# Decoder layer: gated running-sum attention, cross-attention and a top-two expert mixture

A Trainium2 kernel in raw Bass, and a series of changes to it. Each change is traced through the code, then its result is given.

Five engine programs run side by side in one block and are ordered only by named semaphores. The first part projects the input by a four-tap convolution, forms running sums on the vector engine, and normalizes into `x1`. A loop over eight pairs of sequences then does cross-attention: the tensor engine computes scores in banks 0 to 2, weights and sums in banks 3 to 7, and each result is turned into columns of `x2T`, with `a_x2T` counting the copies. The last part routes every token to two of eight experts, splits weights and activations into high and low halves held in two slots, and adds expert outputs into `acc` under `m_l2` and `m_acc`. Two normalizations, with `x2` and the `beta` row added between them, give the output.

## The inputs

The reference program's inputs, by name, type and shape:

~~~text
x: float32 [16, 56, 128]
ctx_768: float32 [16, 1500, 96]
L0_attn_in_proj_w: float32 [128, 288]
L0_attn_conv_w: float32 [4, 1, 288]
L0_attn_conv_b: float32 [288]
L0_attn_theta: float32 [1, 1, 32, 4, 4]
L0_attn_decay_slopes: float32 [28]
L0_attn_anchor_slopes: float32 [4]
L0_attn_score_scale: float32 [32]
L0_attn_deriv_logits: float32 [3]
L0_attn_norm_scale: float32 [32]
L0_attn_W_re: float32 [16, 4]
L0_attn_W_im: float32 [16, 4]
L0_attn_out_proj_w: float32 [128, 128]
L0_xattn_Wq: float32 [128, 128]
L0_xattn_bq: float32 [128]
L0_xattn_Wk: float32 [96, 128]
L0_xattn_bk: float32 [128]
L0_xattn_Wv: float32 [96, 128]
L0_xattn_bv: float32 [128]
L0_ffn_Wr: float32 [8, 128]
L0_ffn_br: float32 [8]
L0_ffn_W1: float32 [8, 512, 128]
L0_ffn_b1: float32 [8, 512]
L0_ffn_W2: float32 [8, 128, 512]
L0_ffn_b2: float32 [8, 128]
L0_ffn_gamma: float32 [128]
L0_ffn_beta: float32 [128]
~~~

## The kernel

This version passes the check below. Parts that the changes do not touch are left out, as marked.

~~~python
from contextlib import ExitStack
from math import log, pi, sqrt
import numpy as np
import concourse.bass as bass
from concourse import mybir
ALU = mybir.AluOpType
ACT = mybir.ActivationFunctionType
AX = mybir.AxisListType
F32 = mybir.dt.float32
F16 = mybir.dt.float16
U32 = mybir.dt.uint32
B, L, D = 16, 56, 128
K, H, M = 32, 4, 4
TAPS = 4
SK, DC = 1500, 96
E, F = 8, 512
T = B * L
HALVES = 2
HB = B // HALVES
HW = HB * L
PAIRS = B // 2
PT = 2 * L
PPH = PAIRS // HALVES
GAP = 64
GT = GAP + L
KP, KC = 125, 12
SN = 500
SB = SK // SN
FC = F // 128
HT = 128
WS = 16.0
MAGIC = 1.5 * 2.0 ** 23
LN_EPS = 1e-5
V_DOWN = 20
FIRST = [("w_in", 3 * D), ("conv_b", 3)]
SMALL = [("theta", M), ("slope", 1), ("dist", L), ("score_scale", 1), ("deriv", 3), ("norm_scale", 2 * M),
# ... lines 37 to 39 left out
def places(names):
    at, n = {}, 0
    for name, width in names:
        at[name] = (n, n + width)
        n += width
    return at, n
class Own:
    def __init__(self, eng, sem):
        self.eng, self.sem, self.base, self.n = eng, sem, 0, 0
    def turn(self, base):
        self.base, self.n = base, 0
    def mark(self, ins):
        ins.then_inc(self.sem, 1)
        self.n += 1
        return self.base + self.n
    def need(self, value):
        self.eng.wait_ge(self.sem, value)
def decoder_kernel(nc, x_T, x_tok, ctx, ctx_T, first, conv_w, small, w_1, w_2, out):
    with ExitStack() as stack:
        def sb(name, shape, dt=F32):
            return stack.enter_context(nc.sbuf_tensor(name, shape, dt))
        def sem(name):
            return stack.enter_context(nc.semaphore(name))
        bank = stack.enter_context(nc.psum_tensor("bank", [128, 8, 512], F32))
# ... lines 64 to 67 left out
        convw_sb = sb("convw_sb", [128, TAPS, 3 * D])
        def par(name, rows=128):
            a, b = at1[name] if name in at1 else at2[name]
            return (first_sb if name in at1 else small_sb)[0:rows, a:b]
# ... lines 72 to 124 left out
        w2h = sb("w2h", [128, 2, FC, D], F16)
        w2l = sb("w2l", [128, 2, FC, D], F16)
        hid = pc[:]
        nh = 2 * FC * PAIRS * HT
        hh = terms[:, 0:nh // 2].bitcast(F16).rearrange("p (s f j t) -> p s f j t", s=2, f=FC, j=PAIRS)
        hl = sums[:, 0:nh // 2].bitcast(F16).rearrange("p (s f j t) -> p s f j t", s=2, f=FC, j=PAIRS)
        x2b = sb("x2b", [PT, PAIRS, D])
        carrier = sb("carrier", [128, 1])
        b1_now = sb("b1_now", [128, 2, FC])
        logit = sb("logit", [PT, PAIRS, E])
        top = sb("top", [PT, PAIRS, 8])
        topi = sb("topi", [PT, PAIRS, 8], U32)
        topf = sb("topf", [PT, PAIRS, 2])
        tsm = sb("tsm", [PT, 6, PAIRS])
        rw = sb("rw", [PT, PAIRS, E])
        rws = sb("rws", [PT, PAIRS, E])
        rwT = sb("rwT", [E, T])
        acc = xtok
        s_in = sem("first_params_loaded")
        s_cw = sem("conv_weights_loaded")
        s_xT = sem("x_transposed_loaded")
        s_par = sem("small_params_loaded")
        s_xtok = sem("x_tokens_loaded")
        s_ctx = [sem(f"ctx_loaded_{s}") for s in range(2)]
# ... lines 149 to 184 left out
        a_et, a_pv, a_u = sem("turned_read"), sem("context_sum_done"), sem("context_sum_read")
        a_ut, a_utsb, a_r = sem("context_sum_turned"), sem("context_sum_turned_read"), sem("values_done")
        a_res, a_rstd, a_x2 = sem("attended_stats_ready"), sem("attend_rstd_ready"), sem("x2_ready")
        a_x2t, a_x2T, a_x2s = sem("x2_turned"), sem("x2T_ready"), sem("x2_split")
        m_wl = sem("expert_weights_split")
        m_log, m_logit, m_e = sem("logits_done"), sem("routing_dve"), sem("routing_exp")
        m_rw, m_rt, m_rwT = (sem("router_weights_ready"), sem("router_weights_turned"),
                              sem("router_weights_T_ready"))
        m_l1, m_relu, m_hl = sem("hidden_done"), sem("relu_done"), sem("hidden_split")
        m_b1, m_x2b = sem("b1_ready"), sem("x2_plus_beta_ready")
        m_l2, m_acc = sem("expert_out_done"), sem("expert_out_added")
        m_pad = sem("hidden_pads_set")
        mo_v = sem("vector_experts_own")
        f_var, f_rstd, f_out = sem("final_variance_ready"), sem("final_rstd_ready"), sem("final_ready")
        s_store = sem("stored")
        block = stack.enter_context(nc.Block())
        Y_BANK, SS_BANK, O_BANK, T_BANK = (6, 0), (7, 1), (2, 3), (5, 4)
        C_EPS, C_HALFPI, C_FACTOR, C_ONE = range(4)
        @block.sync
        def _(sp_):
            sp_.dma_start(first_sb[:], first).then_inc(s_in, 16)
            sp_.dma_start(convw_sb[:].rearrange("p k n -> p (k n)"), conv_w.partition_broadcast(128)).then_inc(s_cw, 16)
            sp_.wait_ge(s_zero, 1)
            sp_.dma_start(xpad[:, :, TAPS - 1:], x_T.rearrange("p (b l) -> p b l", b=B)).then_inc(s_xT, 16)
            sp_.dma_start(small_sb[:], small).then_inc(s_par, 16)
            sp_.dma_start(xtok[:], x_tok.rearrange("(i p) d -> p i d", p=PT)).then_inc(s_xtok, 16)
            def ctx_pair(i, s):
                for j in range(2):
                    sp_.dma_start(ctxT_slot[0:DC, s, j, :], ctx_T[2 * i + j]).then_inc(s_ctxT[s], 16)
            def ctx_rows(i, s):
                for j in range(2):
                    sp_.dma_start(ctx_slot[:, s, j, :, 0:DC],
                                  ctx[2 * i + j]).then_inc(s_ctx[s], 16)
            def load_w(which, e, s):
                src = (w_1, w_2)[which][e]
                sp_.dma_start(w_raw[:, s, which, :], src).then_inc(s_w[2 * which + s], 16)
            for s in range(2):
                ctx_pair(s, s)
                ctx_rows(s, s)
            for s in range(2):
                load_w(0, s, s)
                load_w(1, s, s)
            with sp_.Fori(0, PAIRS // 2 - 1) as t:
                for s in range(2):
                    sp_.wait_ge(a_s, 2 * t + s + 1)
                    ctx_pair(2 * t + s + 2, s)
                    sp_.wait_ge(a_pv, 2 * t + s + 1)
                    ctx_rows(2 * t + s + 2, s)
            with sp_.Fori(0, E // 2 - 1) as t:
                for s in range(2):
                    for which in range(2):
                        sp_.wait_ge(m_wl, 4 * t + 2 * s + 1 + which)
                        load_w(which, 2 * t + s + 2, s)
            for half in range(HALVES):
                w = slice(half * PPH, (half + 1) * PPH)
                sp_.wait_ge(f_out, half + 1)
                sp_.dma_start(out.rearrange("(i p) d -> p i d", p=PT)[:, w, :], x1[:, w, :]).then_inc(s_store, 16)
            sp_.wait_ge(s_store, 16 * HALVES)
        @block.tensor
        def _(pe):
            def project(c):
                for g in range(3):
                    for k in range(TAPS):
                        mm = pe.matmul(bank[:, 3 * c + g, 0:HW], w_conv[:, k, g * D:(g + 1) * D],
                                       xpad[:, HB * c:HB * (c + 1), k:k + L], start=(k == 0), stop=(k == TAPS - 1))
                    mm.then_inc(s_z, 1)
            pe.wait_ge(s_xT, 16)
            pe.wait_ge(s_convw, 1)
            project(0)
            project(1)
            for c in range(HALVES):
                pe.wait_ge(s_blk, 1)
                for n in range(2):
# ... lines 258 to 260 left out
                    for m in range(M):
                        j = n * M + m
                        mm = pe.matmul(bank[:, Y_BANK[c], 0:HW], w_blk[:, j, :], sums[:, j * HW:(j + 1) * HW],
                                       start=(j == 0), stop=(j == 2 * M - 1))
                mm.then_inc(s_y, 1)
                for n in range(2):
                    pe.wait_ge(s_sq, 2 * c + 1 + n)
                    for m in range(M):
                        j = n * M + m
                        mm = pe.matmul(bank[:, SS_BANK[c], 0:HW], par("group_mask"),
                                       squares[:, j * HW:(j + 1) * HW], start=(j == 0), stop=(j == 2 * M - 1))
                mm.then_inc(s_ss, 1)
            for c in range(HALVES):
                pe.wait_ge(s_yg, c + 1)
                for j in range(PPH):
                    mm = pe.matmul(bank[0:PT, O_BANK[c], j * D:(j + 1) * D], y_gated[:, c, j * PT:(j + 1) * PT],
                                   par("w_out"), start=True, stop=True)
                mm.then_inc(s_o, 1)
            for c in range(HALVES):
                pe.wait_ge(s_x1, c + 1)
                for j in range(PPH):
                    mm = pe.transpose(bank[:, T_BANK[c], j * PT:(j + 1) * PT], x1[:, c * PPH + j, :],
                                      ident[0:PT, 0:PT])
                mm.then_inc(s_x1t, 1)
            def query(i):
                pe.matmul(bank[:, 7, 0:PT], par("w_q"), x1T[:, bass.ds(i * PT, PT)],
                          start=True, stop=True).then_inc(a_q, 1)
            def query_keys(i):
                pe.wait_ge(a_qsb, i + 1)
                pe.matmul(bank[0:DC + 1, 7, 128:128 + PT], par("w_k"), q_sb[:], start=True, stop=True).then_inc(a_qk, 1)
            def scores(i, s, turn):
                pe.wait_ge(a_qksb, i + 1)
                pe.wait_ge(s_ctxT[s], turn)
                for j, rows in ((0, GAP), (1, L)):
                    for n in range(SB):
                        mm = pe.matmul(bank[j * GAP:j * GAP + rows, n, 0:SN], qk_sb[:, j * L:j * L + rows],
                                       ctxT_slot[:, s, j, n * SN:(n + 1) * SN], start=True, stop=True)
                mm.then_inc(a_s, 1)
            def turn_weights(i):
                pe.wait_ge(a_exp, i + 1)
                for c in range(KC):
                    mm = pe.transpose(bank[0:KP, 3 + c // 4, (c % 4) * GT:(c % 4 + 1) * GT],
                                      exp_sb[:, c * KP:(c + 1) * KP], ident[0:GT, 0:GT])
                    if c % 4 == 3:
                        mm.then_inc(a_t, 1)
            def context_sum(i, s, turn, after_first):
                pe.wait_ge(a_et, 3 * i + 3)
                pe.wait_ge(s_ctx[s], turn)
                if after_first:
                    pe.wait_ge(a_res, i)
                for j, rows in ((0, GAP), (1, L)):
                    for c in range(KC):
                        mm = pe.matmul(bank[j * GAP:j * GAP + rows, 6, 0:DC + 1],
                                       expT_sb[:, c, j * GAP:j * GAP + rows], ctx_slot[:, s, j, c, :],
                                       start=(c == 0), stop=(c == KC - 1))
                mm.then_inc(a_pv, 1)
            def turn_sum(i):
                pe.wait_ge(a_u, i + 1)
                pe.transpose(bank[0:DC + 1, 7, 256:256 + GT], u_sb[:], ident[0:GT, 0:GT]).then_inc(a_ut, 1)
            def values(i):
                pe.wait_ge(a_utsb, i + 1)
                pe.matmul(bank[0:PT, 6, 128:128 + D + 1], uT_sb[:], w_v[:], start=True, stop=True).then_inc(a_r, 1)
            def turn_x2(i):
                pe.wait_ge(a_x2, i + 1)
                pe.transpose(bank[:, 7, 384:384 + PT], x2_now[:], ident[0:PT, 0:PT]).then_inc(a_x2t, 1)
            def attend_turn(i, s, ctx_now, ctxT_next, first=False, last=False):
                if not first:
                    context_sum(i - 1, 1 - s, ctx_now, True)
                if not first:
                    pe.wait_ge(a_x2T, i)
                if not last:
                    query(i + 1)
                turn_weights(i)
                if not first:
                    if not last:
                        pe.wait_ge(a_qsb, i + 2)
                    turn_sum(i - 1)
                if not last:
                    if not first:
                        pe.wait_ge(a_utsb, i)
                    query_keys(i + 1)
                if not first:
                    values(i - 1)
                if not last:
                    scores(i + 1, 1 - s, ctxT_next)
                if not first:
                    turn_x2(i - 1)
# ... lines 348 to 352 left out
            attend_turn(0, 0, None, 32, first=True)
            with pe.Fori(0, PAIRS // 2 - 1) as t:
                attend_turn(2 * t + 1, 1, 32 * t + 32, 32 * t + 64)
                attend_turn(2 * t + 2, 0, 32 * t + 32, 32 * t + 64)
            attend_turn(PAIRS - 1, 1, 16 * PAIRS, None, last=True)
            context_sum(PAIRS - 1, 1, 16 * PAIRS, True)
            pe.wait_ge(a_x2T, PAIRS)
            turn_sum(PAIRS - 1)
            values(PAIRS - 1)
            turn_x2(PAIRS - 1)
            def hidden(e, s, first=False):
                pe.wait_ge(m_wl, 2 * e + 1)
                for f in range(FC):
                    fs = slice(f * 128, (f + 1) * 128)
                    if not (first and f < 2):
                        pe.wait_ge(m_relu, 8 * e + 2 * f - 2)
                    for n, (w, x) in enumerate(((w1h, x2h), (w1h, x2l), (w1l, x2h))):
                        for c in range(HALVES):
                            mm = pe.matmul(bank[:, 2 * (f % 2) + c, 0:HW], w[:, s, fs],
                                           x[:, c * HW:(c + 1) * HW], start=(n == 0), stop=(n == 2))
                            if n == 2:
                                mm.then_inc(m_l1, 1)
            def outs(e, s):
                pe.wait_ge(m_wl, 2 * e + 2)
                pe.wait_ge(m_hl, 8 * e + 8)
                for half in range(HALVES):
                    pe.wait_ge(m_acc, 2 * e + 1 + half)
                    for j in range(PPH):
                        for f in range(FC):
                            for n, (h_, w_) in enumerate(((hh, w2h), (hh, w2l), (hl, w2h))):
                                mm = pe.matmul(bank[:, 4 + 2 * s + half, j * D:(j + 1) * D],
                                               h_[:, s, f, half * PPH + j, :], w_[:, s, f, :],
                                               start=(f == 0 and n == 0), stop=(f == FC - 1 and n == 2))
                    mm.then_inc(m_l2, 1)
            pe.wait_ge(a_x2T, PAIRS + 1)
            for i in range(PAIRS):
                mm = pe.matmul(bank[0:PT, 4, i * E:(i + 1) * E], x2T[:, i * PT:(i + 1) * PT], par("w_r"),
                               start=True, stop=True)
            mm.then_inc(m_log, 1)
            pe.wait_ge(a_x2s, 2 * PAIRS)
            hidden(0, 0, first=True)
            pe.wait_ge(m_rw, 1)
            for i in range(PAIRS):
                mm = pe.transpose(bank[0:E, 4 + i // PPH, (i % PPH) * PT:(i % PPH + 1) * PT], rw[:, i, :],
                                  ident[0:PT, 0:PT])
            mm.then_inc(m_rt, 1)
            pe.wait_ge(m_rwT, 1)
            for i in range(PAIRS):
                mm = pe.matmul(bank[0:PT, 6 + i // PPH, (i % PPH) * D:(i % PPH + 1) * D],
                               rwT[:, i * PT:(i + 1) * PT], par("b_2", E), start=True, stop=True)
            mm.then_inc(m_l2, 2)
            pe.wait_ge(m_pad, 2)
            with pe.Fori(0, E // 2 - 1) as t:
                for s in range(2):
                    hidden(2 * t + s + 1, 1 - s)
                    outs(2 * t + s, s)
            hidden(E - 1, 1)
            outs(E - 2, 0)
            outs(E - 1, 1)
        @block.scalar
        def _(act):
            own = Own(act, own_a)
            act.preload_act_table_set("natural_log_exp_and_others")
            act.wait_ge(s_sd, 1)
            nc.scalar.activation(sp[:, 1:2], sp[:, 0:1], ACT.Exp, scale=-1.0).then_inc(s_sp, 1)
            nc.scalar.activation(dsm[:, 4:7], dsm[:, 0:3], ACT.Exp).then_inc(s_sp, 1)
            act.wait_ge(s_sp, 1)
            act.wait_ge(s_cst, 1)
            nc.scalar.activation(sp[:, 2:3], sp[:, 1:2], ACT.Ln, bias=cst[:, C_ONE:C_ONE + 1]).then_inc(s_sp, 1)
            act.wait_ge(s_sd, 2)
            nc.scalar.activation(time_w[:], par("dist"), ACT.Exp, scale=sp[:, 3:4]).then_inc(s_sp, 1)
            act.wait_ge(s_in, 16)
            for c in range(HALVES):
                act.wait_ge(s_z, 3 * c + 1)
                nc.scalar.activation(xv[:, c, :], bank[:, 3 * c, 0:HW], ACT.Identity,
                                     bias=par("conv_b")[:, 0:1]).then_inc(s_zact, 1)
                act.wait_ge(s_z, 3 * c + 2)
                gr = own.mark(nc.scalar.activation(xg[:, c, :], bank[:, 3 * c + 1, 0:HW], ACT.Identity,
                                                   bias=par("conv_b")[:, 1:2]))
                act.wait_ge(s_z, 3 * c + 3)
                act.wait_ge(s_sd, 3)
                nc.scalar.activation(sc[:, c, :], bank[:, 3 * c + 2, 0:HW], ACT.Identity, bias=sbias[:],
                                     scale=par("score_scale")).then_inc(s_zact, 2)
                own.need(gr)
                nc.scalar.activation(gate[:, c, :], xg[:, c, :], ACT.Tanh, scale=0.5).then_inc(s_gate, 1)
                act.wait_ge(s_score, c + 1)
                nc.scalar.activation(sc[:, c, :], sc[:, c, :], ACT.Exp).then_inc(s_p, 1)
            def sines(c):
                act.wait_ge(s_phase, c + 1)
                if c:
                    act.wait_ge(s_sum, 3 * c - 2)
                a = own.mark(nc.scalar.activation(pc[:], ph[:], ACT.Abs))
                own.need(a)
                nc.scalar.activation(pc[:], pc[:], ACT.Sin, scale=-1.0,
                                     bias=cst[:, C_HALFPI:C_HALFPI + 1]).then_inc(s_trig, 1)
                nc.scalar.activation(ph[:], ph[:], ACT.Sin).then_inc(s_trig, 1)
            def square(c):
                for n in range(2):
                    act.wait_ge(s_sum, 3 * c + 1 + n)
                    if c:
                        act.wait_ge(s_ss, c)
                    w = slice(n * M * HW, (n + 1) * M * HW)
                    nc.scalar.activation(squares[:, w], sums[:, w], ACT.Square).then_inc(s_sq, 1)
            def factor(c):
                act.wait_ge(s_v, c + 1)
                a = own.mark(nc.scalar.activation(sc[:, c, :], sc[:, c, :], ACT.Ln, scale=2.0 ** -V_DOWN))
                own.need(a)
                nc.scalar.activation(sc[:, c, :], sc[:, c, :], ACT.Exp, scale=-0.5,
                                     bias=cst[:, C_FACTOR:C_FACTOR + 1]).then_inc(s_f, 1)
            def inv_std(own_, var, tmp, to, done):
                a = own_.mark(nc.scalar.activation(tmp, var, ACT.Ln, bias=cst[0:PT, C_EPS:C_EPS + 1]))
                own_.need(a)
                nc.scalar.activation(to, tmp, ACT.Exp, scale=-0.5).then_inc(done, 1)
            act.preload_act_table_set("trig_and_small")
            sines(0)
            square(0)
            sines(1)
            square(1)
            act.preload_act_table_set("natural_log_exp_and_others")
            factor(0)
            factor(1)
            for c in range(HALVES):
                w = slice(c * PPH, (c + 1) * PPH)
                act.wait_ge(s_var, c + 1)
                inv_std(own, mv[:, w, 1], lnv[:, w], rstd[:, w], s_rstd)
# ... lines 478 to 481 left out
            def queries(i):
                act.wait_ge(a_q, i + 1)
                nc.scalar.activation(q_sb[:], bank[:, 7, 0:PT], ACT.Identity, bias=qbias[:],
                                     scale=1.0 / sqrt(D)).then_inc(a_qsb, 1)
            def attend_turn(i, first=False, last=False):
                act.wait_ge(a_max, i + 1)
                nc.scalar.activation(exp_sb.rearrange("q (n k) -> q n k", n=SB), bank[0:GT, 0:SB, 0:SN], ACT.Exp,
                                     bias=neg_max[0:GT, :]).then_inc(a_exp, 1)
                if not last:
                    queries(i + 1)
                act.wait_ge(a_t, 3 * i + 1)
                nc.scalar.copy(expT_sb[:, 0:4, :], bank[0:KP, 3, 0:4 * GT].rearrange("p (c q) -> p c q", c=4)
                               ).then_inc(a_et, 1)
                if not first:
                    after_sum(i - 1)
            def after_sum(i):
                act.wait_ge(a_ut, i + 1)
                nc.scalar.copy(uT_sb[:].rearrange("d (j l) -> d j l", j=2),
                               bank[0:DC + 1, 7, 256:256 + 2 * GAP].rearrange("d (j l) -> d j l", j=2)[:, :, 0:L]
                               ).then_inc(a_utsb, 1)
                act.wait_ge(a_res, i + 1)
                inv_std(loop, mv[:, 0, 1:2], lnv[:, 0:1], rstd[:, 0:1], a_rstd)
# ... lines 504 to 513 left out
            def relu(e, s, first=False):
                nc.scalar.copy(b1_now[:, s, :], b1_at(e)).then_inc(m_b1, 1)
                for f in range(FC):
                    for c in range(HALVES):
                        g = 2 * f + c
                        if g == 0:
                            act.wait_ge(m_b1, e + 1)
                        act.wait_ge(m_l1, 8 * e + g + 1)
                        if g == 0 and not first:
                            act.wait_ge(m_l2, 2 * e)
                        nc.scalar.activation(hh[:, s, f, c * PPH:(c + 1) * PPH, 0:PT], bank[:, g % 4, 0:HW]
                                             .rearrange("p (j t) -> p j t", j=PPH), ACT.Relu, scale=1.0 / WS,
                                             bias=b1_now[:, s, f:f + 1])
                        if not (first and g < 4):
                            act.wait_ge(m_hl, 8 * e + g - 3)
                        nc.scalar.activation(hid[:, g % 4, :], bank[:, g % 4, 0:HW], ACT.Relu, scale=1.0 / WS,
                                             bias=b1_now[:, s, f:f + 1]).then_inc(m_relu, 1)
            def b1_at(e):
                a = at2["b_1"][0]
                return small_sb[:, bass.ds(a + FC * e, FC)]
            act.wait_ge(m_e, 1)
            nc.scalar.activation(tsm[:, 1, :], tsm[:, 0, :], ACT.Exp).then_inc(m_e, 1)
            relu(0, 0, first=True)
            act.wait_ge(m_rt, 1)
            nc.scalar.copy(rwT[:].rearrange("e (h t) -> e h t", h=2), bank[0:E, 4:6, 0:HW]).then_inc(m_rwT, 1)
            with act.Fori(0, E // 2 - 1) as t:
                for s in range(2):
# ... lines 541 to 547 left out
        def _(dve):
            own = Own(dve, own_v)
            V = nc.vector
# ... lines 551 to 566 left out
            own.need(a)
            V.tensor_scalar(dsm[:, 0:3], par("deriv"), dsm[:, 3:4], None, ALU.subtract).then_inc(s_sd, 1)
            own.mark(V.tensor_scalar(theta_t[:], par("theta"), 1.0 / (2 * pi), None, ALU.mult))
            dve.wait_ge(s_sp, 3)
            a = own.mark(V.scalar_tensor_tensor(sp[:, 3:4], par("slope"), 0.0, sp[:, 2:3], ALU.max, ALU.add))
            own.need(a)
            V.tensor_scalar(sp[:, 3:4], sp[:, 3:4], -1.0, None, ALU.mult).then_inc(s_sd, 1)
            V.tensor_tensor(sbias[:], par("conv_b")[:, 2:3], par("score_scale"), ALU.mult).then_inc(s_sd, 1)
            V.tensor_scalar(qbias[:], par("b_q"), 1.0 / sqrt(D), None, ALU.mult).then_inc(s_sd, 1)
            a = own.mark(V.tensor_reduce(dsm[:, 7:8], dsm[:, 4:7], AX.X, ALU.add))
            own.need(a)
# ... lines 578 to 591 left out
            W = M * HW
            def gates(c):
                dve.wait_ge(s_zact, 3 * c + 3)
                V.tensor_scalar(sc[:, c, :], sc[:, c, :], 20.0, -20.0, ALU.min, ALU.max).then_inc(s_score, 1)
                dve.wait_ge(s_gate, c + 1)
                own.mark(V.scalar_tensor_tensor(gate[:, c, :], gate[:, c, :], 1.0, xg[:, c, :], ALU.add, ALU.mult))
            def weights(c):
                pw = terms[:, 2 * W:2 * W + HW]
                a = own.mark(V.tensor_scalar(q0[:], xv[:, c, :], dsm[:, 11:12], dsm[:, 9:10], ALU.mult, ALU.add))
                own.need(a)
                a = own.mark(V.tensor_tensor(q0[:], q0[:], xv[:, c, :], ALU.mult))
                dve.wait_ge(s_p, c + 1)
                dve.wait_ge(s_sp, 4)
                b = own.mark(V.tensor_tensor(pw.rearrange("p (b l) -> p b l", b=HB),
                                             sc[:, c, :].rearrange("p (b l) -> p b l", b=HB),
                                             time_w[:].unsqueeze(1).broadcast_to([128, HB, L]), ALU.mult))
                own.need(b)
                V.scalar_tensor_tensor(q0[:], q0[:], dsm[:, 8:9], pw, ALU.add, ALU.mult).then_inc(s_poly, 1)
            def phases(c):
                dve.wait_ge(s_turns, c + 1)
                for m in range(M):
                    a = own.mark(V.scalar_tensor_tensor(ph[:, m, :], xv[:, c, :], par("theta")[:, m:m + 1],
                                                        ph[:, m, :], ALU.mult, ALU.subtract))
                own.need(a)
                V.tensor_scalar(ph[:], ph[:], 3.1415925, -3.1415925, ALU.min, ALU.max).then_inc(s_phase, 1)
            def run_sums(c):
# ... lines 618 to 621 left out
                if c:
                    dve.wait_ge(s_y, c)
                    dve.wait_ge(s_sq, 2 * c)
                V.tensor_tensor_scan(sums[:, 0:W], reset[:], terms[:, 0:W], 0.0, ALU.mult, ALU.add).then_inc(s_sum, 1)
                b = own.mark(V.tensor_tensor_scan(sums[:, 2 * W:2 * W + HW], reset[:, 0:HW],
                                                  terms[:, 2 * W:2 * W + HW], 0.0, ALU.mult, ALU.add))
                dve.wait_ge(s_im, c + 1)
                V.tensor_tensor_scan(sums[:, W:2 * W], reset[:], terms[:, W:2 * W], 0.0, ALU.mult,
                                     ALU.add).then_inc(s_sum, 2)
                own.need(b)
                a = own.mark(V.tensor_scalar(sc[:, c, :], sums[:, 2 * W:2 * W + HW], 1e-4, sqrt(LN_EPS),
# ... lines 633 to 635 left out
            def split(which, e, s, turn, own_):
                raw = w_raw[:, s, which, :]
                high, low = ((w1h[:, s, :], w1l[:, s, :]),
                             (w2h[:, s].rearrange("p f d -> p (f d)"), w2l[:, s].rearrange("p f d -> p (f d)")))[which]
                dve.wait_ge(s_w[2 * which + s], turn)
                a = own_.mark(V.tensor_scalar(high, raw, WS, None, ALU.mult))
                own_.need(a)
                V.scalar_tensor_tensor(low, raw, WS, high, ALU.mult, ALU.subtract).then_inc(m_wl, 1)
# ... lines 644 to 654 left out
            for c in range(HALVES):
                dve.wait_ge(s_ss, c + 1)
                own.need(dens[c])
                V.scalar_tensor_tensor(sc[:, c, :], bank[:, SS_BANK[c], 0:HW], 1.0 / (2 * H * M), sc[:, c, :],
                                       ALU.mult, ALU.add).then_inc(s_v, 1)
            for c in range(HALVES):
                dve.wait_ge(s_f, c + 1)
# ... lines 662 to 665 left out
            for c in range(HALVES):
                w = slice(c * PPH, (c + 1) * PPH)
                dve.wait_ge(s_o, c + 1)
                a = own.mark(V.tensor_tensor(x1[:, w, :], bank[0:PT, O_BANK[c], 0:PPH * D]
                                             .rearrange("p (j d) -> p j d", j=PPH), xtok[:, w, :], ALU.add))
                own.need(a)
                for j in range(c * PPH, (c + 1) * PPH):
                    a = own.mark(V.bn_stats(stat[:, j, :], x1[:, j, :]))
                own.need(a)
                for j in range(c * PPH, (c + 1) * PPH):
                    ins = V.bn_aggr(mv[:, j, :], stat[:, j, :])
                ins.then_inc(s_var, 1)
            for c in range(HALVES):
                dve.wait_ge(s_rstd, c + 1)
                for j in range(c * PPH, (c + 1) * PPH):
                    ins = V.tensor_scalar(x1[:, j, :], x1[:, j, :], mv[:, j, 0:1], rstd[:, j:j + 1],
                                          ALU.subtract, ALU.mult)
                ins.then_inc(s_x1, 1)
            V.memset(carrier[:], 0.0).then_inc(a_x2T, 1)
            loop = Own(dve, loop_v)
            def query_keys(i):
                dve.wait_ge(a_qk, i + 1)
                V.tensor_copy(qk_sb[:], bank[0:DC + 1, 7, 128:128 + PT]).then_inc(a_qksb, 1)
            def maximum(i):
                dve.wait_ge(a_s, i + 1)
                V.tensor_reduce(neg_max[0:GT, :], bank[0:GT, 0:SB, 0:SN], AX.XY, ALU.max,
                                negate=True).then_inc(a_max, 1)
            def x2T_copy(i):
                dve.wait_ge(a_x2t, i + 1)
                V.tensor_copy(x2T[:, bass.ds(i * PT, PT)], bank[:, 7, 384:384 + PT]).then_inc(a_x2T, 1)
            def sum_copy(i):
                dve.wait_ge(a_pv, i + 1)
                V.tensor_copy(u_sb[:], bank[0:GT, 6, 0:DC + 1]).then_inc(a_u, 1)
            def turned_copy(i):
                for n in (1, 2):
                    dve.wait_ge(a_t, 3 * i + n + 1)
                    V.tensor_copy(expT_sb[:, 4 * n:4 * n + 4, :], bank[0:KP, 3 + n, 0:4 * GT]
                                  .rearrange("p (c q) -> p c q", c=4)).then_inc(a_et, 1)
            def attended(i, second):
# ... lines 705 to 716 left out
                if second:
                    dve.wait_ge(a_x2s, 2 * i - 1)
                V.tensor_scalar(x2_now[:], res[:], mv[:, 0, 0:1], rstd[:, 0:1], ALU.subtract,
                                ALU.mult).then_inc(a_x2, 1)
            def attend_turn(i, first=False, second=False, last=False):
                maximum(i)
                if not first and not second:
                    x2T_copy(i - 2)
                if not first:
                    sum_copy(i - 1)
                turned_copy(i)
                if not last:
                    query_keys(i + 1)
                if not first:
                    attended(i - 1, not second)
# ... lines 732 to 745 left out
            def hidden_low(e, s):
                for f in range(FC):
                    for c in range(HALVES):
                        g = 2 * f + c
                        dve.wait_ge(m_relu, 8 * e + g + 1)
                        w = slice(c * PPH, (c + 1) * PPH)
                        V.tensor_tensor(hl[:, s, f, w, 0:PT], hid[:, g % 4, :].rearrange("p (j t) -> p j t", j=PPH),
                                        hh[:, s, f, w, 0:PT], ALU.subtract).then_inc(m_hl, 1)
            def add_outs(e, s):
                for half in range(HALVES):
                    dve.wait_ge(m_l2, 2 * e + half + 3)
                    dve.wait_ge(m_acc, 2 * e + half + 3)
                    for j in range(PPH):
                        i = half * PPH + j
                        wt = rws[:, i, bass.ds(e, 1)]
                        ins = V.scalar_tensor_tensor(acc[:, i, :], bank[0:PT, 4 + 2 * s + half, j * D:(j + 1) * D],
                                                     wt, acc[:, i, :], ALU.mult, ALU.add)
                    ins.then_inc(m_acc, 1)
            weight_own = Own(dve, mo_v)
            dve.wait_ge(m_log, 1)
            a = own.mark(V.tensor_tensor(logit[:], bank[0:PT, 4, 0:PAIRS * E].rearrange("p (i e) -> p i e", i=PAIRS),
                                         par("b_r", PT).unsqueeze(1).broadcast_to([PT, PAIRS, E]), ALU.add))
            own.need(a)
            for i in range(PAIRS):
# ... lines 770 to 781 left out
            a = own.mark(V.tensor_tensor(tsm[:, 4, :], tsm[:, 1, :], tsm[:, 3, :], ALU.mult))
            iota = par("iota", PT).unsqueeze(1).broadcast_to([PT, PAIRS, E])
            def spread(x):
                return x.unsqueeze(2).broadcast_to([PT, PAIRS, E])
            own.mark(V.tensor_tensor(rw[:], iota, spread(topf[:, :, 0]), ALU.is_equal))
            b = own.mark(V.tensor_tensor(rws[:], iota, spread(topf[:, :, 1]), ALU.is_equal))
            own.need(b)
            own.mark(V.tensor_tensor(rw[:], rw[:], spread(tsm[:, 3, :]), ALU.mult))
            b = own.mark(V.tensor_tensor(rws[:], rws[:], spread(tsm[:, 4, :]), ALU.mult))
            own.need(b)
            a = own.mark(V.tensor_tensor(rw[:], rw[:], rws[:], ALU.add))
            own.need(a)
            V.tensor_scalar(rws[:], rw[:], 1.0 / WS, None, ALU.mult).then_inc(m_rw, 1)
            hidden_low(0, 0)
            dve.wait_ge(m_l2, 2)
            for half in range(HALVES):
                w = slice(half * PPH, (half + 1) * PPH)
                ins = V.tensor_tensor(acc[:, w, :], bank[0:PT, 6 + half, :].rearrange("p (j d) -> p j d", j=PPH),
                                      x2[:, w, :], ALU.add)
            ins.then_inc(m_acc, 4)
            with dve.Fori(0, E // 2 - 1) as t:
                for s in range(2):
                    e = 2 * t + s
                    if s == 0:
                        weight_own.turn(4 * t)
                    dve.wait_ge(m_l2, 2 * e + 2)
                    split(1, e + 1, 1 - s, 16 * t + 16 * (1 + s), weight_own)
                    dve.wait_ge(m_l1, 8 * e + 8)
                    split(0, e + 2, s, 16 * t + 32, weight_own)
                    hidden_low(e + 1, 1 - s)
                    add_outs(e, s)
            dve.wait_ge(m_l2, 2 * (E - 2) + 2)
            weight_own.turn(4 * (E // 2 - 1))
            split(1, E - 1, 1, 16 * (E // 2), weight_own)
            hidden_low(E - 1, 1)
            add_outs(E - 2, 0)
            add_outs(E - 1, 1)
            for n in range(2):
                for half in range(HALVES):
                    if n == 0:
                        dve.wait_ge(m_acc, 2 * E + 3 + half)
                    for j in range(half * PPH, (half + 1) * PPH):
                        a = own.mark(V.bn_stats(stat[:, j, :], acc[:, j, :]))
                    own.need(a)
                    for j in range(half * PPH, (half + 1) * PPH):
                        ins = V.bn_aggr(mv[:, j, :], stat[:, j, :])
                    ins.then_inc(f_var, 1)
                for half in range(HALVES):
                    w = slice(half * PPH, (half + 1) * PPH)
                    dve.wait_ge(f_rstd, 2 * n + half + 1)
                    to = (acc, x1)[n]
                    for j in range(half * PPH, (half + 1) * PPH):
                        ins = V.tensor_scalar(to[:, j, :], acc[:, j, :], mv[:, j, 0:1], rstd[:, j:j + 1],
                                              ALU.subtract, ALU.mult)
                    if n:
                        ins.then_inc(f_out, 1)
                        continue
                    a = own.mark(ins)
                    own.need(a)
                    a = own.mark(V.tensor_tensor(acc[:, w, :], acc[:, w, :], par("gamma", PT).unsqueeze(1)
                                                 .broadcast_to([PT, PPH, D]), ALU.mult))
                    own.need(a)
                    if half == 0:
                        dve.wait_ge(m_x2b, 1)
                    a = own.mark(V.tensor_tensor(acc[:, w, :], acc[:, w, :], x2b[:, w, :], ALU.add))
                    own.need(a)
        @block.gpsimd
        def _(pool):
            own = Own(pool, own_g)
            G = nc.gpsimd
            G.memset(xpad[:, :, 0:TAPS - 1], 0.0).then_inc(s_zero, 1)
            for s in range(2):
                a = own.mark(G.memset(ctx_slot[:, s, :, :, DC:DC + 1], 1.0))
            own.need(a)
            G.memset(ctxT_slot[DC:DC + 1], 1.0).then_inc(s_ones, 1)
            pool.wait_ge(s_ones, 1)
            pool.wait_ge(s_cst, 1)
            for c in range(HALVES):
                pool.wait_ge(s_zact, 3 * c + 1)
                pool.wait_ge(s_sd, 2)
                if c:
                    pool.wait_ge(s_im, c)
                for m in range(M):
                    a = own.mark(G.tensor_scalar(ph[:, m, :], xv[:, c, :], theta_t[:, m:m + 1], MAGIC,
                                                 ALU.mult, ALU.add))
                own.need(a)
                G.tensor_scalar(ph[:], ph[:], -MAGIC, 2 * pi, ALU.add, ALU.mult).then_inc(s_turns, 1)
                pool.wait_ge(s_trig, 2 * c + 2)
                pool.wait_ge(s_poly, c + 1)
                if c:
                    pool.wait_ge(s_sum, 3 * c)
                W = M * HW
                ins = G.tensor_tensor(terms[:, W:2 * W].rearrange("p (m w) -> p m w", m=M), ph[:],
                                      q0[:].unsqueeze(1).broadcast_to([128, M, HW]), ALU.mult)
                ins.then_inc(s_im, 1)
            loop = Own(pool, loop_g)
            def keep(i):
                pool.wait_ge(a_x2, i + 1)
                G.tensor_copy(x2[:, bass.ds(i, 1), :].rearrange("p i d -> p (i d)"), x2_now[:]).then_inc(a_x2s, 1)
                pool.wait_ge(a_x2T, i + 2)
                xs = bass.ds(i * PT, PT)
                a = loop.mark(G.tensor_copy(x2h[:, xs], x2T[:, xs]))
                loop.need(a)
                G.tensor_tensor(x2l[:, xs], x2T[:, xs], x2h[:, xs], ALU.subtract).then_inc(a_x2s, 1)
            with pool.Fori(0, PAIRS) as i:
                loop.turn(i)
                keep(i)
            pool.wait_ge(a_x2s, 2 * PAIRS)
            G.tensor_tensor(x2b[:], x2[:], par("beta", PT).unsqueeze(1).broadcast_to([PT, PAIRS, D]),
                            ALU.add).then_inc(m_x2b, 1)
            for x in (hh, hl):
                G.memset(x.rearrange("p s f j t -> p (s f j) t")[:, :, PT:HT], 0.0).then_inc(m_pad, 1)
    return nc
def kernel(x, ctx_768, L0_attn_in_proj_w, L0_attn_conv_w, L0_attn_conv_b, L0_attn_theta, L0_attn_decay_slopes,
           L0_attn_anchor_slopes, L0_attn_score_scale, L0_attn_deriv_logits, L0_attn_norm_scale, L0_attn_W_re,
           L0_attn_W_im, L0_attn_out_proj_w, L0_xattn_Wq, L0_xattn_bq, L0_xattn_Wk, L0_xattn_bk, L0_xattn_Wv,
# ... lines 898 to 901 left out
    def f32(a):
        return np.asarray(a)
    def rows(a):
        return np.broadcast_to(f32(a).reshape(1, -1), (128, f32(a).size))
    def pad(a):
        a = f32(a)
        return np.concatenate([a, np.zeros((128 - a.shape[0], a.shape[1]), a.dtype)])
# ... lines 909 to 916 left out
    small = {
# ... lines 918 to 922 left out
        "norm_scale": np.tile(ns, (K, 1)),
        "w_ri": np.tile(w_ri.reshape(H, 2 * M * H), (K, 1)),
# ... lines 925 to 953 left out
    args = [nc.dram_tensor(name, a.shape, mybir.dt.from_np(a.dtype), kind="ExternalInput").ap()
            for name, a in arrays.items()]
    out = nc.dram_tensor("out", (T, D), F32, kind="ExternalOutput").ap()
# ... lines 957 to 960 left out
~~~

## The check

Each version is built for the chip and then run in the instruction-level simulator with its race detector on. The run must end, and the outputs must be finite and agree with the reference within bounds. A version can fail by a data race (a PSUM bank conflict among them), a semaphore race, a deadlock, NaN or inf, wrong values, a read of memory that it has not written, or a refusal by the build. The simulator fills memory that was never written with NaN and refuses most reads of bytes that still belong to an earlier tile.

## Change 1, to the kernel above

~~~diff
--- before.py
+++ after.py
@@ -327,7 +327,7 @@
                 if not first:
                     context_sum(i - 1, 1 - s, ctx_now, True)
                 if not first:
-                    pe.wait_ge(a_x2T, i)
+                    pe.wait_ge(a_x2T, i - 1)
                 if not last:
                     query(i + 1)
                 turn_weights(i)
@@ -356,7 +356,7 @@
                 attend_turn(2 * t + 2, 0, 32 * t + 32, 32 * t + 64)
             attend_turn(PAIRS - 1, 1, 16 * PAIRS, None, last=True)
             context_sum(PAIRS - 1, 1, 16 * PAIRS, True)
-            pe.wait_ge(a_x2T, PAIRS)
+            pe.wait_ge(a_x2T, PAIRS - 1)
             turn_sum(PAIRS - 1)
             values(PAIRS - 1)
             turn_x2(PAIRS - 1)
@@ -384,7 +384,7 @@
                                                h_[:, s, f, half * PPH + j, :], w_[:, s, f, :],
                                                start=(f == 0 and n == 0), stop=(f == FC - 1 and n == 2))
                     mm.then_inc(m_l2, 1)
-            pe.wait_ge(a_x2T, PAIRS + 1)
+            pe.wait_ge(a_x2T, PAIRS)
             for i in range(PAIRS):
                 mm = pe.matmul(bank[0:PT, 4, i * E:(i + 1) * E], x2T[:, i * PT:(i + 1) * PT], par("w_r"),
                                start=True, stop=True)
~~~

The change lowers three `a_x2T` waits on the tensor engine by one: in `attend_turn`, before the last `turn_sum`, and before the router matmuls. Two things are to be checked: whether `x2T_copy` has finished with `bank` 7 before the tensor engine next writes there, and whether every column of `x2T` is written before the matmuls with `par("w_r")` read it.

`V.memset(carrier[:], 0.0).then_inc(a_x2T, 1)` still gives the first count, so `x2T_copy(i)` raises `a_x2T` to i + 2. In tensor turn 2 the wait is now for 1, which the memset alone meets, and `query(3)` then writes `bank[:, 7, 0:PT]`. The vector engine reads `bank[:, 7, 384:384 + PT]` in `x2T_copy(0)`, which stands in its turn 2 behind `maximum(2)`. Ahead of the query, `context_sum(1, ...)` waits for `a_et` of 6, counted by the copies of turns 0 and 1, and for `a_res` of 1, which `rstd` and then `x2_now` for pair 0 come after. Neither covers `x2T_copy(0)`.

The columns are disjoint, but the Trainium skill's PSUM page says that a TensorE write and a VectorE read collide on one bank and quadrant whatever bytes they touch.

The router wait is now for 8, reached by `x2T_copy(6)`, while columns 784 to 895 come from `x2T_copy(7)`, count 9. That second fault lies after the attention loop, so the bank 7 conflict is met first.

Verdict: it fails with a data race.

Result: the version failed with a data race.

~~~text
PsumBankConflict: PSUM bank conflict (core 0): PE WRITE(bank) and the earlier DVE READ(bank) both use PSUM bank 7, partitions 0-31, and nothing orders them: the earlier instruction is DVE instruction #122 and engine PE is only synchronized with DVE instructions through #120. Two engines may not access one 2048-byte PSUM bank within the same 32-partition quadrant at the same time, reads included and whether or not their bytes overlap (here partitions 0-127 on DVE and 0-127 on PE): the bank is one single-ported RAM per partition and the hardware does not arbitrate. On trn2 the NEFF runs to completion and NRT reports TRAINIUM_NC_ERROR_TYPE_PSUM_COLLISION (NRT_EXEC_COMPLETED_WITH_ERR, code 1004), a colliding read can return corrupted data and a colliding Activation or DVE write is mostly dropped; measured for every pairing of a PE write, an Activation read or write and a DVE read or write in one block, clean across quadrants and across banks. Order the two with a semaphore wait, or put them on different banks. (neuron-cc's scheduler fences such pairs, in a pass concourse does not run; Tile serializes the accesses to each PSUM bank.)
[cut]
~~~

## Change 2, to the kernel above

~~~diff
--- before.py
+++ after.py
@@ -188,8 +188,8 @@
         a_x2t, a_x2T, a_x2s = sem("x2_turned"), sem("x2T_ready"), sem("x2_split")
         m_wl = sem("expert_weights_split")
         m_log, m_logit, m_e = sem("logits_done"), sem("routing_dve"), sem("routing_exp")
-        m_rw, m_rt, m_rwT = (sem("router_weights_ready"), sem("router_weights_turned"),
-                              sem("router_weights_T_ready"))
+        m_rw, m_rt, m_rwT, m_b2, m_acc0 = (sem("router_weights_ready"), sem("router_weights_turned"),
+                                          sem("router_weights_T_ready"), sem("b2_done"), sem("acc_started"))
         m_l1, m_relu, m_hl = sem("hidden_done"), sem("relu_done"), sem("hidden_split")
         m_b1, m_x2b = sem("b1_ready"), sem("x2_plus_beta_ready")
         m_l2, m_acc = sem("expert_out_done"), sem("expert_out_added")
@@ -327,7 +327,7 @@
                 if not first:
                     context_sum(i - 1, 1 - s, ctx_now, True)
                 if not first:
-                    pe.wait_ge(a_x2T, i)
+                    pe.wait_ge(a_x2T, i - 1)
                 if not last:
                     query(i + 1)
                 turn_weights(i)
@@ -356,7 +356,7 @@
                 attend_turn(2 * t + 2, 0, 32 * t + 32, 32 * t + 64)
             attend_turn(PAIRS - 1, 1, 16 * PAIRS, None, last=True)
             context_sum(PAIRS - 1, 1, 16 * PAIRS, True)
-            pe.wait_ge(a_x2T, PAIRS)
+            pe.wait_ge(a_x2T, PAIRS - 1)
             turn_sum(PAIRS - 1)
             values(PAIRS - 1)
             turn_x2(PAIRS - 1)
@@ -384,7 +384,7 @@
                                                h_[:, s, f, half * PPH + j, :], w_[:, s, f, :],
                                                start=(f == 0 and n == 0), stop=(f == FC - 1 and n == 2))
                     mm.then_inc(m_l2, 1)
-            pe.wait_ge(a_x2T, PAIRS + 1)
+            pe.wait_ge(a_x2T, PAIRS)
             for i in range(PAIRS):
                 mm = pe.matmul(bank[0:PT, 4, i * E:(i + 1) * E], x2T[:, i * PT:(i + 1) * PT], par("w_r"),
                                start=True, stop=True)
@@ -400,7 +400,7 @@
             for i in range(PAIRS):
                 mm = pe.matmul(bank[0:PT, 6 + i // PPH, (i % PPH) * D:(i % PPH + 1) * D],
                                rwT[:, i * PT:(i + 1) * PT], par("b_2", E), start=True, stop=True)
-            mm.then_inc(m_l2, 2)
+            mm.then_inc(m_b2, 1)
             pe.wait_ge(m_pad, 2)
             with pe.Fori(0, E // 2 - 1) as t:
                 for s in range(2):
@@ -520,7 +520,7 @@
                             act.wait_ge(m_b1, e + 1)
                         act.wait_ge(m_l1, 8 * e + g + 1)
                         if g == 0 and not first:
-                            act.wait_ge(m_l2, 2 * e)
+                            act.wait_ge(m_l2, 2 * e - 2)
                         nc.scalar.activation(hh[:, s, f, c * PPH:(c + 1) * PPH, 0:PT], bank[:, g % 4, 0:HW]
                                              .rearrange("p (j t) -> p j t", j=PPH), ACT.Relu, scale=1.0 / WS,
                                              bias=b1_now[:, s, f:f + 1])
@@ -681,7 +681,6 @@
                     ins = V.tensor_scalar(x1[:, j, :], x1[:, j, :], mv[:, j, 0:1], rstd[:, j:j + 1],
                                           ALU.subtract, ALU.mult)
                 ins.then_inc(s_x1, 1)
-            V.memset(carrier[:], 0.0).then_inc(a_x2T, 1)
             loop = Own(dve, loop_v)
             def query_keys(i):
                 dve.wait_ge(a_qk, i + 1)
@@ -753,7 +752,7 @@
                                         hh[:, s, f, w, 0:PT], ALU.subtract).then_inc(m_hl, 1)
             def add_outs(e, s):
                 for half in range(HALVES):
-                    dve.wait_ge(m_l2, 2 * e + half + 3)
+                    dve.wait_ge(m_l2, 2 * e + half + 1)
                     dve.wait_ge(m_acc, 2 * e + half + 3)
                     for j in range(PPH):
                         i = half * PPH + j
@@ -793,7 +792,7 @@
             own.need(a)
             V.tensor_scalar(rws[:], rw[:], 1.0 / WS, None, ALU.mult).then_inc(m_rw, 1)
             hidden_low(0, 0)
-            dve.wait_ge(m_l2, 2)
+            dve.wait_ge(m_b2, 1)
             for half in range(HALVES):
                 w = slice(half * PPH, (half + 1) * PPH)
                 ins = V.tensor_tensor(acc[:, w, :], bank[0:PT, 6 + half, :].rearrange("p (j d) -> p j d", j=PPH),
@@ -810,7 +809,7 @@
                     split(0, e + 2, s, 16 * t + 32, weight_own)
                     hidden_low(e + 1, 1 - s)
                     add_outs(e, s)
-            dve.wait_ge(m_l2, 2 * (E - 2) + 2)
+            dve.wait_ge(m_l2, 2 * (E - 2))
             weight_own.turn(4 * (E // 2 - 1))
             split(1, E - 1, 1, 16 * (E // 2), weight_own)
             hidden_low(E - 1, 1)
@@ -878,7 +877,7 @@
             def keep(i):
                 pool.wait_ge(a_x2, i + 1)
                 G.tensor_copy(x2[:, bass.ds(i, 1), :].rearrange("p i d -> p (i d)"), x2_now[:]).then_inc(a_x2s, 1)
-                pool.wait_ge(a_x2T, i + 2)
+                pool.wait_ge(a_x2T, i + 1)
                 xs = bass.ds(i * PT, PT)
                 a = loop.mark(G.tensor_copy(x2h[:, xs], x2T[:, xs]))
                 loop.need(a)
~~~

The change drops the `carrier` memset's increment of `a_x2T`, counts the `b_2` matmuls on `m_b2` instead of `m_l2`, and lowers most waits on `a_x2T` and `m_l2` to match. Two things are to be checked: whether every `m_l2` wait, the vector loop's unedited `2 * e + 2` included, is reachable and late enough, and whether every `a_x2T` wait covers the `x2T_copy` it needs.

Without the `b_2` count, `outs(e, s)` raises `m_l2` to 2e + 1 and 2e + 2. `add_outs` waits for its own half, 2e + half + 1. `relu(e)` refills the `hh` slot that `outs(e - 2)` read, and waits for that end, 2e - 2. The wait before the last `split` is for 12, the end of `outs(5)`. The loop's `2 * e + 2` now means the end of `outs(e)`, later than the needed `outs(e - 1)`.

It is reachable. `hidden(e + 1)` and `outs(e)` need `m_wl` of 2e + 3, present before vector turn e: 13 splits stand in loop and tail, `outs(7)` waits for 16, so three precede the loop. They need `m_hl` of 8e + 8, `m_acc` of 2e + 2, and groups 0 to 3 of `relu(e + 1)`, whose `m_hl` waits stop at 8e + 8. None needs vector turn e.

`x2T_copy(i)` now raises `a_x2T` to i + 1. Turn i waits for i - 1, `x2T_copy(i - 2)`; the last `turn_sum` for 7, `x2T_copy(6)`; the router for 8, `x2T_copy(7)`; `keep(i)` for i + 1, its own copy.

Verdict: it passes the check.

Result: the version passed the check.

## Change 3, to the kernel above

~~~diff
--- before.py
+++ after.py
@@ -804,7 +804,7 @@
                     e = 2 * t + s
                     if s == 0:
                         weight_own.turn(4 * t)
-                    dve.wait_ge(m_l2, 2 * e + 2)
+                    dve.wait_ge(m_l2, 2 * e)
                     split(1, e + 1, 1 - s, 16 * t + 16 * (1 + s), weight_own)
                     dve.wait_ge(m_l1, 8 * e + 8)
                     split(0, e + 2, s, 16 * t + 32, weight_own)
~~~

The change lowers the `m_l2` wait ahead of `split(1, e + 1, 1 - s, ...)` in the vector engine's expert loop from `2 * e + 2` to `2 * e`. Two things are to be checked: whether `outs(e - 1, 1 - s)` has finished reading that slot of `w2h` and `w2l` before the overwrite, and whether the first turn, at `e` of 0, overwrites nothing still to be read.

`outs(e - 1, 1 - s)` reads the slot that `split(1, e + 1, 1 - s, ...)` overwrites. The `b_2` matmuls add 2 to `m_l2`, so its second half ends the count at 2 + 2(e - 1) + 2 = 2e + 2. The vector engine's preceding turn closes with `add_outs(e - 1, 1 - s)`, whose half 1 waits for 2(e - 1) + 1 + 3 = 2e + 2. At `e` of 1, for instance, `add_outs(0, 0)` has waited for 3 and 4, and `outs(0, 0)` ends at 4.

That wait stands ahead of the `split` in the same program. The Trainium skill's TensorE page says matmuls complete in program order, so the increment on the last matmul covers all reads of the slot. The lowered wait is already satisfied, and the overwrite is ordered.

At `e` of 0 the new wait is for 0. `dve.wait_ge(m_l2, 2)` has already been passed ahead of the loop. The `split` fills slot 1, and `outs(0, 0)` reads slot 0. The first reader of slot 1 is `outs(1, 1)`, which waits for `m_wl` of 4. Nothing still to be read is overwritten.

Verdict: it passes the check.

Result: the version passed the check.
